# A change to a kernel

A Trainium2 kernel in raw Bass. Each change is traced through the code before it is run; then its result is given, and at the end why.

## The inputs

From the reference program:

~~~python
kernel_name = 'mk_xattn_seq_d1_seqx_r4_8c71c4'
~~~

The reference program's inputs, by name, type and shape:

~~~text
x: float32 [4, 512, 256]
ctx_1024: float32 [4, 1024, 256]
L0_xattn_sa_wq: float32 [256, 256]
L0_xattn_sa_bq: float32 [256]
L0_xattn_sa_wk: float32 [256, 256]
L0_xattn_sa_bk: float32 [256]
L0_xattn_sa_wv: float32 [256, 256]
L0_xattn_sa_bv: float32 [256]
L0_xattn_sa_wo: float32 [256, 256]
L0_xattn_sa_bo: float32 [256]
L0_xattn_ca_wq: float32 [256, 256]
L0_xattn_ca_bq: float32 [256]
L0_xattn_ca_wk: float32 [256, 256]
L0_xattn_ca_bk: float32 [256]
L0_xattn_ca_wv: float32 [256, 256]
L0_xattn_ca_bv: float32 [256]
L0_xattn_ca_wo: float32 [256, 256]
L0_xattn_ca_bo: float32 [256]
L0_xattn_ln1_g: float32 [256]
L0_xattn_ln1_b: float32 [256]
L0_xattn_ln2_g: float32 [256]
L0_xattn_ln2_b: float32 [256]
L0_xattn_ln3_g: float32 [256]
L0_xattn_ln3_b: float32 [256]
L0_xattn_router_w: float32 [256, 8]
L0_xattn_router_b: float32 [8]
L0_xattn_e_w1: float32 [8, 256, 1024]
L0_xattn_e_b1: float32 [8, 1024]
L0_xattn_e_w2: float32 [8, 1024, 256]
L0_xattn_e_b2: float32 [8, 256]
~~~

## The kernel

This version passes the check below. Parts that the changes do not touch are left out, as marked.

~~~python
import concourse.bass as bass
from concourse import mybir
from contextlib import ExitStack
F32 = mybir.dt.float32
BF16 = mybir.dt.bfloat16
I32 = mybir.dt.int32
U32 = mybir.dt.uint32
ACT = mybir.ActivationFunctionType
ALU = mybir.AluOpType
X = mybir.AxisListType.X
P = 128
B, S, SE, D = 4, 512, 1024, 256
H, HD = 16, 16
E, FF = 8, 1024
DC, FC = D // P, FF // P
QT, ET = S // P, SE // P
TT = B * QT
TOK = B * S
G = 4
UNITS = H // G
# ... lines 21 to 32 left out
CAP = TOK + P
ROW = D + 2
LAST_BATCH = TT - QT
# ... lines 36 to 40 left out
class Count:
    def __init__(self, per, ring=1):
        self.n, self.per, self.pad = 0, per, -per % ring
        self.taken = 0
        self.register, self.end = None, None
    def at(self, k=0):
        return self.n + k if self.register is None else self.register * (self.per + self.pad) + (self.n + k)
    def turns(self, of, amount, k=0):
        n = amount * (self.n // of + k)
        return n if self.register is None else self.register * (self.per // of * amount) + n
    def next(self):
        self.n += 1
        self.taken += 1
        if self.n == self.end:
            self.n += self.pad
            return 1 + self.pad
        return 1
    def enter(self, register):
        self.register, self.end = register, self.n + self.per
    def leave(self, runs):
        assert self.n == self.end + self.pad, (self.n, self.end, self.pad)
        self.n += (runs - 1) * (self.per + self.pad)
        self.register, self.end = None, None
def counted(ev):
# ... lines 65 to 75 stand in the diff
            ("stack", s) for s in range(SPLITS))
        per = {name: 0 for name in names}
        for ev in BODY:
            for name in counted(ev):
                per[name] += 1
        self.named = {name: Count(per[name], RING if name in ("v", "a") else 1) for name in names}
        self.v, self.a, self.step = self.named["v"], self.named["a"], self.named["step"]
        self.split, self.rows = self.named["split"], self.named["rows"]
        self.tile, self.pv = self.named["tile"], self.named["pv"]
        self.begun, self.unit = self.named["begun"], self.named["unit"]
        self.out, self.norm = self.named["out"], self.named["norm"]
        self.load_x, self.load_ctx, self.load_res = self.named["load_x"], self.named["load_ctx"], self.named["load_res"]
        self.stack = [self.named[("stack", s)] for s in range(SPLITS)]
        assert self.rows.per % AHEAD_ROWS == 0 and all(c.per % 2 == 0 for c in (self.split, self.tile, self.unit, self.pv))
    def do(self, step, ev, where):
        names = counted(ev)
        want = {name: self.named[name].taken + names.count(name) for name in names}
        step(ev, where)
        for name, n in want.items():
            while self.named[name].taken < n:
                self.named[name].next()
            assert self.named[name].taken == n, (ev, name)
# ... lines 98 to 102 left out
def walk(eng, c, step):
    for ev in START:
        c.do(step, ev, Where(None))
    with eng.Fori(0, LOOPED) as r:
        for x in c.named.values():
            x.enter(r)
        for ev in BODY:
            c.do(step, ev, Where(r))
    for x in c.named.values():
        x.leave(LOOPED)
    for ev in REST:
        c.do(step, ev, Where(None))
def max_steps(kind, u):
# ... lines 116 to 120 left out
    return tiles + [("max_parts", kind, u)]
def with_rows(items, after=2):
    out, due = [], []
    for it in items:
# ... lines 125 to 128 left out
        if it[0] == "max_parts":
            due.append((after, ("max_rows",) + it[1:]))
    return out + [e for _, e in due]
def score_steps(kind, u, kt):
    wide = 1 if kind or kt < 2 else 2 if kt == 2 else 4
    groups = [tuple(range(j, j + wide)) for j in range(0, G, wide)]
    return [("score", kind, u, kt, js, js == groups[-1]) for js in groups]
LEAD = 14
AHEAD = 6.0
def max_weight(ev):
    if ev[0] == "max_parts":
        return 2.0
    if ev[0] == "max_rows":
        return 0.5
    return 1.0 if ev[1] else 0.15 + len(ev[3]) * (ev[4] + 1) * P / 512
def attention_steps(units, pieces, maxima, held=3):
    seq = []
    weigh = None
    for n, (kind, u) in enumerate(units):
        turn = None
        for kt in range(ET if kind else QT):
            steps = score_steps(kind, u, kt)
            weight = (1.0 if kind else 1.0 - 0.2 * kt) * (4.0 / len(steps))
            for i, e in enumerate(steps):
                seq += [(x, 0) for x in pieces.get((n, kt, i), [])]
                seq.append((e, weight))
                if i == min(1, len(steps) - 1):
                    if turn and kt == 1:
                        seq.append((turn, 0))
                    if weigh:
                        seq += [(x, 0) for x in weigh]
                        if weigh[-1][0] == "o_out":
                            turn = ("o_turn",) + weigh[-1][1:]
            weigh = [("weigh", kind, u, kt)]
        weigh.append(("o_out", kind, u))
    own = maxima[:maxima.index(("max_rows", 1, 0))] if ("max_rows", 1, 0) in maxima else maxima
    t, starts = 0.0, []
    for e, x in seq:
        if e[0] == "score" and e[3] == 0 and e[4][0] == 0 and t > 0:
            starts.append((t, ("max_rows",) + e[1:3]))
        t += x
    cost = [max_weight(e) for e in maxima]
    upto = [sum(cost[:i + 1]) for i in range(len(cost))]
    due = [(max(s - AHEAD, 0.0), upto[maxima.index(e)]) for s, e in starts if e in own]
    due.append((t, upto[len(maxima) - held - 1]))
    out, now, cur, taken = [], 0.0, 0.0, 0
    for e, x in seq:
        if now > 0 and e[0] == "score" and e[3] == 0 and e[4][0] == 0 and ("max_rows",) + e[1:3] in own[taken:]:
            stop = taken + maxima[taken:].index(("max_rows",) + e[1:3]) + 1
            out += maxima[taken:stop]
            taken, cur = stop, max(cur, upto[stop - 1])
        out.append(e)
        rate = max((n - cur) / max(s - now, x, 1e-6) for s, n in due if n > cur or s == t)
        cur += max(rate, 0.0) * x
        now += x
        while taken < len(maxima) - held and upto[taken] <= cur + 1e-6:
            out.append(maxima[taken])
            taken += 1
    out += weigh + pieces.get("end", []) + maxima[taken:]
    return out + [("o_turn",) + weigh[-1][1:]]
SELF = [(0, u) for u in range(UNITS)]
CROSS = [(1, u) for u in range(UNITS)]
def fixed(b):
    return lambda r: b
SELF_IN = [("split", 0), ("split", 2), ("split", 1), ("split", 3), ("values", 0, 0), ("values", 0, 1)]
POS = {"q1": (0, 0, 0), "v3": (0, 1, 0), "att1": (0, 1, 0), "out1": (0, 2, 0), "stats1": (0, 2, 0), "k2": (0, 3, 0), "norm1": (0, 4, 0),
       "k3": (0, 5, 0), "turn1": (0, 6, 0), "route": (0, 7, 0), "bias": (2, 0, 0),
# ... lines 196 to 199 left out
def make_steps():
    first_max = with_rows([e for u in range(UNITS) for e in max_steps(0, u)])
    per_batch = [e for k, u in SELF + CROSS[1:] + CROSS[:1] for e in max_steps(k, u)]
    all_max = with_rows(max_steps(1, 0) + per_batch * (B - 1) + [e for u in range(1, UNITS) for e in max_steps(1, u)])
    per = len(per_batch) + len(SELF + CROSS)
    cut = len(max_steps(1, 0)) + 1 + LEAD
    start = [("load_x", fixed(0)), ("load_ctx", fixed(0)), ("load_res", fixed(0))] + SELF_IN + [("constants",), ("load_x", fixed(1))]
    early = len(max_steps(0, 0)) + 5
    start += first_max[:early] + [("rest_in",), ("add_bias",)]
    pieces = {(0, 1, 0): [("split", 4)], (0, 2, 0): [("split", 5)], (1, 0, 0): [("values", 1, 0)], (1, 2, 0): [("values", 1, 1)],
              (2, 0, 0): [("values", 1, 2)]}
# ... lines 211 to 219 stand in the diff
        def at(name):
            n, *rest = POS[name]
            return (n + (u1 if name in AFTER_SELF else 0), *rest)
# ... lines 223 to 236 stand in the diff
            put(*at("att0"), ("att_turn", 0))
            put(*at("out0"), ("out", 0))
            put(*at("stats0"), ("stats", 0), *loads["res"])
            put(*at("norm0"), ("norm", 0, s_tile, False))
            put(*at("turn0"), ("norm_turn", 0))
            put(*at("q0"), ("turned",), ("split", 8))
            put(*at("k0"), ("split", 4))
            put(*at("k1"), ("split", 5))
            if self_next:
                for name, e in (("s0", ("split", 0)), ("s2", ("split", 2)), ("s1", ("split", 1)), ("s3", ("split", 3)),
                                ("sv0", ("values", 0, 0)), ("sv1", ("values", 0, 1))):
                    put(*at(name), e)
            put(*at("v0"), ("values", 1, 0))
            put(*at("v1"), ("values", 1, 1))
            put(*at("v2"), ("values", 1, 2))
        else:
            put(0, 1, 2, ("split", 6))
            put(0, 2, 0, ("split", 7))
# ... lines 255 to 271 stand in the diff
def decoder_layer(nc, a, out):
    ctx = ExitStack()
    with ctx:
        def sb(name, shape, dt=F32):
            return ctx.enter_context(nc.sbuf_tensor(name, shape, dt))
        def sem(name):
            return ctx.enter_context(nc.semaphore(name))
        parts_dram = nc.dram_tensor("parts_scratch", (SPLITS, PARTS, P, S), BF16).ap()
        max_dram = nc.dram_tensor("max_scratch", (2, PARTS, G * S), BF16).ap()
        slots_dram = nc.dram_tensor("slots_in", (E * CAP, ROW), F32).ap()
        y_dram = nc.dram_tensor("token_out", (3 * TOK + P, D), F32).ap()
        x2_all = sb("x2_all", [P, TT, ROW])
        top_val = sb("top_val", [P, TT, 8])
# ... lines 285 to 288 left out
        token_i = sb("token_i", [P, TT], I32)
        big = [sb(f"stack_or_weights{i}", [P, 2, DC * FF]) for i in range(2)]
        w1 = [t[:, 0, :].rearrange("p (c n) -> p c n", c=DC) for t in big]
# ... lines 292 to 294 left out
        logits = sb("logits", [P, TT, E])
        ident = sb("ident", [P, P])
        ident_b = sb("ident_b", [P, P], BF16)
        ln_gb = sb("ln_gb", [P, 6, D])
        stats = sb("stats", [P, QT, 6])
# ... lines 300 to 303 left out
        v_bank = [ctx.enter_context(nc.psum_tensor(f"v_bank{i}", [P, 512], F32)) for i in range(RING)]
        a_bank = [ctx.enter_context(nc.psum_tensor(f"a_bank{i}", [P, 512], F32)) for i in range(RING)]
        o_bank = [ctx.enter_context(nc.psum_tensor(f"o_bank{i}", [P, 512], F32)) for i in range(2)]
# ... lines 307 to 311 left out
        route = sem("route")
# ... lines 313 to 326 left out
        o_out = sem("o_out")
# ... lines 328 to 337 left out
        def sba(name, shape, dt=F32):
            return att_ctx.enter_context(nc.sbuf_tensor(name, shape, dt))
        w = {n: sba("w_" + n, [P, DC, D]) for n in ("sa_wq", "sa_wk", "sa_wv", "sa_wo", "ca_wq", "ca_wk", "ca_wv", "ca_wo")}
        router_w = sba("w_router", [P, DC, E])
        bias = {n: sba("b_" + n, [P, DC]) for n in ("sa_bq", "sa_bk", "sa_bv", "ca_bq", "ca_bk", "ca_bv")}
# ... lines 343 to 345 left out
        xt = sba("xt", [P, DC, S])
        ctxt = sba("ctxt", [P, DC, SE])
        xres = sba("xres", [P, QT, D])
        parts = [sba(f"parts{i}", [P, PARTS, S], BF16) for i in range(2)]
        rest = [sba(f"rest{i}", [P, S]) for i in range(2)]
# ... lines 351 to 357 left out
        o_t = sba("o_t", [P, DC, S])
# ... lines 359 to 391 left out
        class Routing:
# ... lines 393 to 406 left out
            def choose(self, step):
# ... lines 408 to 411 left out
                step(vec.tensor_tensor(self.one_hot, self.idx_f.unsqueeze(3).to_broadcast([P, 2, n, E]),
                                       expert_no[:, :].unsqueeze(1).unsqueeze(1).to_broadcast([P, 2, n, E]), ALU.is_equal))
                step(vec.tensor_tensor(self.taken, self.one_hot[:, 0].rearrange("p t e -> p (t e)"),
                                       self.one_hot[:, 1].rearrange("p t e -> p (t e)"), ALU.add))
# ... lines 416 to 419 left out
            def place(self, step, bank):
# ... lines 421 to 423 left out
                step(vec.tensor_tensor_scan(out=self.running.rearrange("p e t -> p (e t)"), data0=self.segment.rearrange("p e t -> p (e t)"),
                                            data1=self.total.rearrange("p e t -> p (e t)"), initial=0.0, op0=ALU.mult, op1=ALU.add))
                step(vec.tensor_tensor(self.slot, self.running, self.total, ALU.subtract))
                step(vec.tensor_tensor(self.slot, self.slot, within, ALU.add))
                step(vec.tensor_tensor(self.slot, self.slot, expert_end[:, :].unsqueeze(2).to_broadcast([P, E, n]), ALU.add))
                step(vec.tensor_tensor(self.picked, self.one_hot, self.slot.rearrange("p e t -> p t e").unsqueeze(1).to_broadcast([P, 2, n, E]),
                                       ALU.mult),
                     vec.tensor_tensor(expert_end[:, :], expert_end[:, :], self.running[:, :, n - 1], ALU.add))
                step(vec.reduce_sum(self.slot_f, self.picked, X))
                vec.tensor_copy(x2_all[:, self.t0:self.t0 + n, D + 1], self.idx_f[:, 0, :]).then_inc(slots_ready, 1)
# ... lines 434 to 437 left out
        def _(sp):
# ... lines 439 to 446 left out
            for i, n in enumerate(("sa_bo", "ca_bo")):
                sp.dma_start(out_b[:, i, :], a[n].rearrange("(o n) -> o n", o=1).to_broadcast([P, D])).then_inc(const_in, 16)
            for i, n in enumerate(("ln1_g", "ln1_b", "ln2_g", "ln2_b", "ln3_g", "ln3_b")):
                sp.dma_start(ln_gb[:, i, :], a[n].rearrange("(o n) -> o n", o=1).to_broadcast([P, D])).then_inc(const_in, 16)
            sp.dma_start(router_b[:, :], a["router_b"].rearrange("(o n) -> o n", o=1).to_broadcast([P, E])).then_inc(const_in, 16)
# ... lines 452 to 455 left out
            def step(ev, where):
                k, args = ev[0], ev[1:]
                if k == "split":
# ... lines 459 to 465 left out
                    if c.pv.n:
                        sp.wait_ge(pv_done, c.pv.at(2))
# ... lines 468 to 471 left out
                elif k == "experts_in":
                    sp.wait_ge(pv_done, c.pv.at(2))
                    for i in range(2):
                        load_weights(sp, i, i)
                elif k == "max_rows":
                    kind, u = args
                    c.v.next()
                    i, n = c.rows.n % 2, c.rows.n % AHEAD_ROWS
                    c.rows.next()
                    sp.wait_ge(v_free, c.v.at(RING))
                    sp.dma_start(max_dram[i].rearrange("j (c t) -> (j c) t", t=P), max_t[:, :]).then_inc(maxt_out, 16)
                    sp.wait_ge(maxt_out, c.rows.at() * 16 + 16)
# ... lines 484 to 486 left out
        def _(pool):
            c = Counts()
            def step(ev, where):
                k, args = ev[0], ev[1:]
                if k == "stats":
                    c.out.next()
                if k == "load_x":
# ... lines 494 to 497 left out
                elif k == "load_ctx":
# ... lines 499 to 502 left out
                elif k == "constants":
# ... lines 504 to 511 left out
                    nc.gpsimd.iota(token_i[:, :], [[P, TT]], base=0, channel_multiplier=1).then_inc(const_made, 1)
# ... lines 513 to 526 left out
                    nc.gpsimd.memset(x2_all[:, TT - QT:TT, 0:D], 0.0).then_inc(const_made, 1)
                elif k == "place":
                    pool.wait_ge(slots_ready, 2)
                    pool.wait_ge(kept, c.norm.at())
                    for t in range(LAST_BATCH):
                        for kk in range(2):
                            pool.indirect_dma_start(out=slots_dram, out_offset=bass.IndirectOffsetOnAxis(ap=early.slot_i[:, kk, t:t + 1], axis=0),
                                                    in_=x2_all[:, t, :], in_offset=None).then_inc(scattered, 16)
                    pool.wait_ge(scattered, 16 * 2 * LAST_BATCH)
                elif k == "split":
# ... lines 537 to 539 left out
                    nc.gpsimd.tensor_tensor(parts[i][:, 2, :], rest[i][:, :], parts[i][:, 1, :], ALU.subtract).then_inc(split_done, 1)
                elif k == "rest_in":
                    pool.wait_ge(const_in, 16 * N_LOADS)
                elif k == "add_bias":
                    pool.wait_ge(x_in, c.load_res.at() * 16)
                    nc.gpsimd.tensor_tensor(xres[:, :, :], xres[:, :, :], out_b[:, 0:1, :].to_broadcast([P, QT, D]), ALU.add).then_inc(bias_added, 1)
                elif k == "norm" and not args[2]:
                    kind, tile = args[0], args[1](where.r)
                    yk = y[kind]
                    c.norm.next()
                    gam, bet = (ln_gb[:, 2 * kind + i:2 * kind + i + 1, :].to_broadcast([P, QT, D]) for i in range(2))
                    pool.wait_ge(centred, c.norm.at() * QT)
                    nc.gpsimd.tensor_tensor(yk[:, :, :], yk[:, :, :], gam, ALU.mult).then_inc(scaled, 1)
                    pool.wait_ge(scaled, c.norm.at())
                    nc.gpsimd.tensor_tensor(yk[:, :, :], yk[:, :, :], bet, ALU.add).then_inc(y_ready, 1)
                    pool.wait_ge(y_ready, c.norm.at())
                    pool.sem_inc(passed, 1)
                    dst = x2_all[:, bass.ds(tile * QT, QT), 0:D]
                    if kind:
                        nc.gpsimd.tensor_copy(dst, yk[:, :, :]).then_inc(kept, 1)
                    else:
                        nc.gpsimd.tensor_tensor(dst, yk[:, :, :], out_b[:, 1:2, :].to_broadcast([P, QT, D]), ALU.add).then_inc(kept, 1)
                elif k == "load_res":
                    pool.dma_start(xres[:, :, :], x_d[:, bass.ds(args[0](where.r) * QT, QT), :]).then_inc(x_in, 16)
                elif k == "stats":
                    pool.wait_ge(mean_ready, c.out.at())
                    pool.sem_inc(passed, 1)
                    nc.gpsimd.tensor_scalar(rstd[:, :], mv[:, :, 1], EPS, None, ALU.add).then_inc(pool_step, 1)
# ... lines 568 to 571 left out
        def _(pe):
# ... lines 573 to 584 left out
            def transpose_y(kind):
                for ch in range(DC):
# ... lines 587 to 593 left out
            def step(ev, where):
                k, args = ev[0], ev[1:]
                if k == "split":
                    s = args[0]
                    wname, src, _, ch, t0 = projection(s)
                    if s == 0:
                        pe.wait_ge(xt_in, c.load_x.at() * 16)
                    elif s == 4:
                        pe.wait_ge(ctx_in, c.load_ctx.at() * 16)
# ... lines 603 to 632 left out
                elif k == "max_rows":
                    bank, n = v_next()
                    c.rows.next()
                    pe.wait_ge(maxp_ready, c.rows.at())
# ... lines 637 to 639 left out
                elif k == "score":
                    kind, u, kt, js, last_of_tile = args
                    if kt == 0 and js[0] == 0:
                        pe.wait_ge(max_in[c.begun.n % AHEAD_ROWS], c.begun.turns(AHEAD_ROWS, 16, 1))
                    bank, inc = a_next()
                    q0 = 0 if kind else kt * P
                    n = S - q0
                    for i, j in enumerate(js):
                        lhs = k_stack[kind][0:KM, G * u + j, kt * P:(kt + 1) * P]
# ... lines 649 to 653 left out
                    if last_of_tile:
                        probs_ready.append(c.a.at(RING))
                elif k == "weigh":
                    kind, u, kt = args
                    o = o_bank[c.unit.n % 2]
                    q0 = 0 if kind else kt * P
                    if kt == 0:
                        pe.wait_ge(o_out, c.unit.at(1))
                    pe.wait_ge(a_free, probs_ready.pop(0))
                    for j in range(G):
                        last = nc.tensor.matmul(o[32 * j:32 * (j + 1), q0:S], v_ext[kind][:, kt, G * u + j, :], probs[c.pv.n % 2][:, j, q0:S],
                                                start=(kt == 0), stop=(kt == (ET if kind else QT) - 1))
                    last.then_inc(pv_done, 1)
                    c.pv.next()
                elif k == "o_turn":
                    bank, n = v_next()
                    pe.wait_ge(o_out, c.unit.at(2))
                    for q in range(QT):
                        last = nc.tensor.transpose(bank[:, q * P:(q + 1) * P], o_sb[(c.unit.n - 1) % 2][:, q * P:(q + 1) * P], ident[:, :])
                    last.then_inc(v_full, n)
                elif k == "att_turn":
                    pe.wait_ge(v_free, c.v.at(RING))
                    transpose_y(args[0])
                elif k == "out":
                    kind = args[0]
                    pe.wait_ge(a_free, c.a.at(RING))
                    for pair in range(QT // 2):
                        bank, n = v_next()
                        for i in range(2):
                            t = 2 * pair + i
                            for kk in range(DC):
                                last = nc.tensor.matmul(bank[:, i * D:(i + 1) * D], o_t[:, kk, t * P:(t + 1) * P],
                                                        w["ca_wo" if kind else "sa_wo"][:, kk, :], start=(kk == 0), stop=(kk == DC - 1))
                        last.then_inc(v_full, n)
                elif k == "norm_turn":
                    pe.wait_ge(y_ready, c.norm.at())
# ... lines 690 to 692 left out
                elif k == "turned":
                    pe.wait_ge(a_free, follow_up.pop())
                elif k == "constants":
                    pe.wait_ge(const_made, 13)
                    pe.wait_ge(const_cast, 1)
                elif k == "rest_in":
                    pe.wait_ge(const_in, 16 * N_LOADS)
                    pe.wait_ge(const_cast, CASTS)
                elif k == "cross_made":
                    pe.wait_ge(const_made, 17)
                elif k == "place":
                    bank, n = v_next()
                    pe.wait_ge(route, chosen(1))
                    early.rank(bank).then_inc(v_full, n)
                elif k == "route":
                    bank, n = v_next()
                    for q in range(QT):
                        for kk in range(DC):
                            last = nc.tensor.matmul(bank[:, q * E:(q + 1) * E], o_t[:, kk, q * P:(q + 1) * P], router_w[:, kk, :],
                                                    start=(kk == 0), stop=(kk == DC - 1))
# ... lines 713 to 716 left out
        def _(sc):
            sc.wait_ge(first_in, 16 * FIRST_LOADS)
            sc.sem_inc(a_free, RING)
            sc.sem_inc(o_out, 2)
# ... lines 721 to 726 left out
            def to_o_t(bname=None):
                for ch in range(DC):
# ... lines 729 to 731 left out
            def step(ev, where):
                k, args = ev[0], ev[1:]
# ... lines 734 to 742 left out
                elif k == "values":
# ... lines 744 to 747 left out
                elif k == "score":
                    kind, u, kt, js, last_of_tile = args
                    q0 = 0 if kind else kt * P
# ... lines 751 to 756 left out
                    if last_of_tile:
                        c.tile.next()
                elif k == "o_out":
                    sc.wait_ge(pv_done, c.pv.at(2))
                    nc.scalar.activation(o_sb[c.unit.n % 2][:, :], o_bank[c.unit.n % 2][:, :], ACT.Identity).then_inc(o_out, 1)
                    c.unit.next()
                elif k == "att_turn":
                    to_o_t("ca_bv" if args[0] else "sa_bv")
                elif k == "norm_turn":
# ... lines 766 to 768 left out
        def _(dve):
# ... lines 770 to 783 left out
            def route_step(*instructions):
                for ins in instructions:
                    ins.then_inc(route, 1)
                    routed[0] += 1
                dve.wait_ge(route, routed[0])
            def step(ev, where):
                k, args = ev[0], ev[1:]
                if k == "split":
# ... lines 792 to 794 left out
                    p, r = parts[c.split.n % 2], rest[c.split.n % 2]
                    c.split.next()
                    dve.wait_ge(high_done, c.split.at())
                    nc.vector.scalar_tensor_tensor(out=r[:, :], in0=bank[:, :], scalar=bias[bname][:, ch:ch + 1], in1=p[:, 0, :],
                                                   op0=ALU.add, op1=ALU.subtract).then_inc(v_free, n)
# ... lines 800 to 807 left out
                elif k == "max_parts":
# ... lines 809 to 812 left out
                    else:
                        own(nc.vector.tensor_scalar(max_q[:, :], raw[:, :, 0], -1.0, None, ALU.mult))
# ... lines 815 to 818 left out
                elif k == "max_rows":
                    bank, n = v_job()
                    c.rows.next()
                    dve.wait_ge(maxt_out, c.rows.at() * 16)
                    nc.vector.tensor_copy(max_t[:, :], bank[0:PARTS * G * QT, 0:P // 2].bitcast(BF16)).then_inc(v_free, n)
                elif k == "o_turn":
                    kind, u = args
                    if u == 0 and c.norm.n:
                        dve.wait_ge(kept, c.norm.at())
                    dve.wait_ge(v_free, c.v.at(RING))
                    bank, n = v_job()
                    heads = bank[:, :].rearrange("p (q h e) -> p q h e", q=QT, e=2 * HD)
                    own(nc.vector.reciprocal(recip[:, :, :], heads[:, :, :, HD]))
                    nc.vector.tensor_tensor(y[kind][:, :, G * HD * u:G * HD * (u + 1)].rearrange("p q (h d) -> p q h d", d=HD),
                                            heads[:, :, :, 0:HD], recip[:, :, :].unsqueeze(3).to_broadcast([P, QT, G, HD]),
                                            ALU.mult).then_inc(v_free, n)
                elif k == "out":
                    kind = args[0]
                    dve.wait_ge(*((kept, c.norm.at()) if kind else (bias_added, c.load_res.at())))
                    for pair in range(QT // 2):
                        bank, n = v_job()
                        old = x2_all[:, bass.ds(args[1](where.r) * QT + 2 * pair, 2), 0:D] if kind else xres[:, 2 * pair:2 * pair + 2, :]
                        nc.vector.tensor_tensor(y[kind][:, 2 * pair:2 * pair + 2, :], bank[:, :].rearrange("p (t d) -> p t d", d=D),
                                                old, ALU.add).then_inc(v_free, n)
                elif k == "stats":
                    kind = args[0]
                    dve.wait_ge(v_free, c.v.at(RING))
                    own(*[nc.vector.bn_stats(stats[:, q, :], y[kind][:, q, :]) for q in range(QT)])
                    dve.sem_inc(passed, 1)
                    c.out.next()
                    for q in range(QT):
                        ins = nc.vector.bn_aggr(mv[:, q, :], stats[:, q, :])
# ... lines 851 to 857 left out
                elif k == "norm":
                    kind = args[0]
                    c.norm.next()
                    dve.wait_ge(rstd_ready, c.norm.at())
                    for q in range(QT):
                        nc.vector.tensor_scalar(y[kind][:, q, :], y[kind][:, q, :], mv[:, q, 0:1], rstd[:, q:q + 1], ALU.subtract,
                                                ALU.mult).then_inc(centred, 1)
                    if args[2]:
                        yk, dst = y[kind], x2_all[:, args[1](None) * QT:(args[1](None) + 1) * QT, 0:D]
                        gam, bet = (ln_gb[:, 2 * kind + i:2 * kind + i + 1, :].to_broadcast([P, QT, D]) for i in range(2))
                        dve.wait_ge(centred, c.norm.at() * QT)
                        nc.vector.tensor_tensor(yk[:, :, :], yk[:, :, :], gam, ALU.mult).then_inc(scaled, 1)
                        dve.wait_ge(scaled, c.norm.at())
                        nc.vector.tensor_tensor(yk[:, :, :], yk[:, :, :], bet, ALU.add).then_inc(y_ready, 1)
                        dve.wait_ge(y_ready, c.norm.at())
                        if kind:
                            nc.vector.tensor_copy(dst, yk[:, :, :]).then_inc(kept, 1)
                        else:
                            nc.vector.tensor_tensor(dst, yk[:, :, :], out_b[:, 1:2, :].to_broadcast([P, QT, D]), ALU.add).then_inc(kept, 1)
                elif k == "constants":
# ... lines 878 to 882 left out
                elif k == "rest_in":
                    dve.wait_ge(const_in, 16 * N_LOADS)
                    nc.vector.tensor_copy(expert_no[:, :], expert_i[:, :]).then_inc(const_cast, 1)
                    nc.vector.tensor_copy(x2_all[:, :, D], token_i[:, :]).then_inc(const_cast, 1)
                    dve.wait_ge(const_cast, 6)
                    nc.vector.tensor_scalar(expert_row[:, :], expert_no[:, :], float(CAP), None, ALU.mult).then_inc(const_cast, 1)
                    nc.vector.tensor_scalar(expert_end[:, :], expert_no[:, :], float(CAP), None, ALU.mult).then_inc(const_cast, 1)
                    dve.wait_ge(const_cast, CASTS)
                elif k == "cross_made":
                    dve.wait_ge(const_made, 17)
                elif k == "choose":
                    dve.wait_ge(v_free, c.v.at(RING))
                    early.choose(route_step)
                    assert routed[0] == chosen(1)
                elif k == "place":
                    bank, n = v_job()
                    last = early.place(route_step, bank)
# ... lines 900 to 902 left out
                elif k == "route":
                    bank, n = v_job()
                    nc.vector.tensor_tensor(logits[:, bass.ds(args[0](where.r) * QT, QT), :], bank[:, 0:QT * E].rearrange("p (q e) -> p q e", e=E),
                                            router_b[:, :].unsqueeze(1).to_broadcast([P, QT, E]), ALU.add).then_inc(v_free, n)
# ... lines 907 to 913 left out
        x_col = sb("x_col", [P, DC, P])
# ... lines 915 to 920 left out
        late = Routing(sb("route_late", [P, QT * D]), TT - QT, TT)
# ... lines 922 to 928 left out
        shifted = sb("shifted", [P, TT, E])
        exps = sb("exps", [P, TT, E])
        second = sb("second", [P, TT])
        exp_sum = sb("exp_sum", [P, TT])
        prob_step = sb("prob_step", [P, TT])
        gelu_warm = sb("gelu_warm", [P, 1])
        top_w = sb("top_w", [P, 2, TT])
        y_got = sb("y_got", [P, TT, 2, D])
# ... lines 937 to 944 left out
        step_ready, w_ready = sem("step_ready"), sem("w_ready")
        counts_ready = sem("counts_ready")
        scattered_late = sem("scattered_late")
        x_in_slots = sem("x_in_slots")
        row_ready = sem("row_ready")
        t_full, xcol_ready = sem("t_full"), sem("xcol_ready")
        h_full, gelu_done = sem("h_full"), sem("gelu_done")
        y_full, y_evac, y_stored = sem("y_full"), sem("y_evac"), sem("y_stored")
        to_half, to_ready = sem("to_half"), sem("to_ready")
        got = [sem(f"got{n}") for n in range(TT // QT)]
# ... lines 955 to 960 stand in the diff
        h_bank = [a_bank[0], a_bank[1], a_bank[2], v_bank[0]]
        t_bank, y_bank = v_bank[1], v_bank[2]
        LAST = E // 2 - 1
        def expert_tiles(eng, e, body, row=None):
            first = eng.value_load(first_i[0:1, bass.ds(e, 1)], min_val=0, max_val=SLOT_TILES)
            count = eng.value_load(tiles_i[0:1, bass.ds(e, 1)], min_val=1, max_val=TOK // P)
            with eng.Fori(0, count) as i:
                g = nc.s_assert_within(eng.snap(first + i), 0, SLOT_TILES - 1,
                                       skip_runtime_bounds_check_because="all experts' tiles together are at most SLOT_TILES")
                if row is None:
                    body(g)
                else:
                    body(g, e * CAP + i * P)
            return first + count
        block = ctx.enter_context(nc.Block())
        @block.sync
        def _(sp):
            sp.dma_start(b1[:, :], a["e_b1"]).then_inc(moe_const, 16)
            sp.dma_start(b2[:, :, :], a["e_b2"].rearrange("(o e) n -> o e n", o=1).to_broadcast([P, E, D])).then_inc(moe_const, 16)
            sp.wait_ge(pads_ready, 1)
            sp.wait_ge(counts_ready, 1)
            for e in range(E):
                end = sp.value_load(end_i[0:1, e:e + 1], min_val=e * CAP, max_val=e * CAP + TOK)
                sp.dma_start(slots_dram[bass.ds(end, P), :], pad_rows[:, :]).then_inc(pads_out, 16)
# ... lines 985 to 1000 left out
            for k in range(2):
                g = nc.s_assert_within(sp.snap(first + count + k), 0, SLOT_TILES + 1,
                                       skip_runtime_bounds_check_because="all experts' tiles together are at most SLOT_TILES")
                load_tile(g, 0)
            sp.wait_ge(y_stored, (first + count) * 16)
            sp.sem_inc(passed, 1)
            y_view = y_dram.rearrange("(t p) d -> p t d", p=P)
            for n in range(TT // QT):
                for k in range(2):
                    sp.dma_start(y_got[:, n * QT:(n + 1) * QT, k, :], y_view[:, k * TT + n * QT:k * TT + (n + 1) * QT, :]).then_inc(got[n], 16)
            out_view = out.rearrange("(t p) d -> p t d", p=P)
            for n in range(TT // QT):
                sp.wait_ge(fin_ready, n + 1)
                sp.dma_start(out_view[:, n * QT:(n + 1) * QT, :], x2_all[:, n * QT:(n + 1) * QT, 0:D]).then_inc(out_done, 16)
            sp.wait_ge(out_done, 16 * TT // QT)
        @block.gpsimd
        def _(pool):
            nc.gpsimd.memset(pad_rows[:, :], 0.0).then_inc(moe_made, 1)
            nc.gpsimd.iota(pad_i[:, :], [[0, 1]], base=2 * TOK, channel_multiplier=1).then_inc(moe_made, 1)
            pool.wait_ge(moe_made, 2)
            nc.gpsimd.tensor_copy(pad_rows[:, D:D + 1], pad_i[:, :]).then_inc(pads_ready, 1)
            pool.wait_ge(slots_ready, 4)
            for t in range(TT - QT, TT):
                for k in range(2):
                    pool.indirect_dma_start(out=slots_dram, out_offset=bass.IndirectOffsetOnAxis(ap=late.slot_i[:, k, t - late.t0:t - late.t0 + 1], axis=0),
                                            in_=x2_all[:, t, :], in_offset=None).then_inc(scattered_late, 16)
            pool.wait_ge(scattered_late, 16 * 2 * QT)
            pool.wait_ge(counts_ready, 1)
            pool.sem_inc(counts_ready, 1)
            def tile(g):
                pool.wait_ge(to_ready, g + 1)
                pool.wait_ge(y_evac, g + 2)
                pool.sem_inc(passed, 1)
                pool.indirect_dma_start(out=y_dram, out_offset=bass.IndirectOffsetOnAxis(ap=to_i[:, 0:1], axis=0),
# ... lines 1035 to 1040 stand in the diff
            late.rank(v_bank[0]).then_inc(rank_full, 1)
            def transpose_row(g):
                pe.wait_ge(row_ready, g + 1)
                for c in range(DC):
                    last = nc.tensor.transpose(t_bank[:, c * P:(c + 1) * P], x_row[:, c * P:(c + 1) * P], ident[:, :])
                last.then_inc(t_full, 1)
            pe.wait_ge(counts_ready, 2)
            transpose_row(0)
            def tile(i, g):
                pe.wait_ge(xcol_ready, g + 1)
                for f in range(FC):
                    pe.wait_ge(gelu_done, g * FC + f + 1)
                    for c in range(DC):
                        last = nc.tensor.matmul(h_bank[f % HB][:, 0:P], w1[i][:, c, f * P:(f + 1) * P], x_col[:, c, :],
                                                start=(c == 0), stop=(c == DC - 1))
# ... lines 1056 to 1067 left out
        def _(sc):
# ... lines 1069 to 1086 left out
            for n in range(TT // QT):
# ... lines 1088 to 1090 left out
                for q in range(QT):
                    t = n * QT + q
                    nc.scalar.activation(x2_all[:, t, 0:D], x2_all[:, t, 0:D], ACT.Identity, bias=shift_m[:, q:q + 1],
                                         scale=rstd[:, q:q + 1]).then_inc(normed, 1)
        @block.vector
        def _(dve):
            dve.sem_inc(y_evac, 1)
            nc.vector.memset(ones_f[:, :], 1.0).then_inc(route, 1)
            done = [chosen(1) + placed(1) + 1]
            def step(*instructions):
                for ins in instructions:
                    ins.then_inc(route, 1)
                    done[0] += 1
                dve.wait_ge(route, done[0])
            late.choose(step)
            assert done[0] == chosen(2)
            dve.wait_ge(rank_full, 1)
            late.place(step, v_bank[0]).then_inc(slots_ready, 1)
            step(nc.vector.tensor_tensor(tiles_f[:, :], expert_end[:, :], expert_row[:, :], ALU.subtract),
                 nc.vector.tensor_copy(end_i[:, :], expert_end[:, :]))
            step(nc.vector.tensor_scalar(tiles_f[:, :], tiles_f[:, :], float(P - 1), None, ALU.add))
# ... lines 1112 to 1115 left out
            step(nc.vector.tensor_tensor_scan(out=tiles_run[:, :], data0=ones_f[:, :], data1=tiles_f[:, :], initial=0.0,
                                              op0=ALU.mult, op1=ALU.add))
            step(nc.vector.tensor_tensor(first_f[:, :], tiles_run[:, :], tiles_f[:, :], ALU.subtract))
            nc.vector.tensor_copy(first_i[:, :], first_f[:, :]).then_inc(counts_ready, 1)
            step(nc.vector.tensor_tensor(shifted[:, :, :], logits[:, :, :], top_val[:, :, 0:1].to_broadcast([P, TT, E]), ALU.subtract))
# ... lines 1121 to 1124 left out
            step(nc.vector.tensor_tensor(prob_step[:, :], second[:, :], exp_sum[:, :], ALU.mult))
            nc.vector.tensor_tensor(prob_step[:, :], prob_step[:, :], exp_sum[:, :], ALU.subtract).then_inc(step_ready, 1)
            dve.wait_ge(w_ready, 1)
            step(nc.vector.tensor_scalar(top_w[:, 1, :], prob_step[:, :], 1.0, None, ALU.add))
            step(nc.vector.reciprocal(top_w[:, 0, :], top_w[:, 1, :]))
            step(nc.vector.tensor_tensor(top_w[:, 1, :], top_w[:, 0, :], prob_step[:, :], ALU.mult))
            dve.wait_ge(counts_ready, 2)
            def copy_column(g):
                dve.wait_ge(t_full, g + 1)
                nc.vector.tensor_copy(x_col[:, :, :], t_bank[:, 0:D].rearrange("p (c t) -> p c t", c=DC)).then_inc(xcol_ready, 1)
# ... lines 1135 to 1142 left out
            with dve.Fori(0, E // 2) as pair:
                for i in range(2):
                    e = 2 * pair + i
                    def tile(g):
# ... lines 1147 to 1151 left out
                        nc.vector.tensor_scalar(to_f[:, :], if_second, expert_no[:, bass.ds(e, 1)], float(TOK), ALU.not_equal, ALU.mult).then_inc(to_half, 1)
                        dve.wait_ge(to_half, g + 1)
                        dve.sem_inc(passed, 1)
                        nc.vector.tensor_tensor(to_i[:, :], to_f[:, :], token, ALU.add).then_inc(to_ready, 1)
                        dve.wait_ge(y_full, g + 1)
                        nc.vector.tensor_tensor(y_row[:, :], y_bank[:, 0:D], b2[:, bass.ds(e, 1), :].rearrange("p o d -> p (o d)"),
                                                ALU.add).then_inc(y_evac, 1)
# ... lines 1159 to 1165 left out
            def combine(n):
                ts = range(n * QT, (n + 1) * QT)
                dve.wait_ge(got[n], 32)
                for k in range(2):
                    fstep(*[nc.vector.scalar_tensor_tensor(out=x2_all[:, t, 0:D], in0=y_got[:, t, k, :], scalar=top_w[:, k, t:t + 1],
                                                           in1=x2_all[:, t, 0:D], op0=ALU.mult, op1=ALU.add) for t in ts])
                fstep(*[nc.vector.bn_stats(stats[:, t % QT, :], x2_all[:, t, 0:D]) for t in ts])
                if n:
                    dve.wait_ge(normed, n * QT)
                fstep(*[nc.vector.bn_aggr(mv[:, t % QT, :], stats[:, t % QT, :]) for t in ts])
                nc.vector.tensor_scalar(rstd[:, :], mv[:, :, 1], EPS, None, ALU.add).then_inc(var_ready, 1)
            def invert(n):
                dve.wait_ge(root_ready, n + 1)
                fstep(nc.vector.reciprocal(rstd[:, :], rstd[:, :]))
                nc.vector.scalar_tensor_tensor(out=shift_m[:, :], in0=mv[:, :, 0], scalar=-1.0, in1=rstd[:, :], op0=ALU.mult,
                                               op1=ALU.mult).then_inc(move_ready, 1)
                dve.wait_ge(move_ready, n + 1)
            def stretch(n):
                x2 = x2_all[:, n * QT:(n + 1) * QT, 0:D]
                dve.wait_ge(normed, (n + 1) * QT)
                fstep(nc.vector.tensor_tensor(x2, x2, ln_gb[:, 4:5, :].to_broadcast([P, QT, D]), ALU.mult))
# ... lines 1187 to 1194 stand in the diff
    "ln1_g", "ln1_b", "ln2_g", "ln2_b", "ln3_g", "ln3_b", "router_w", "router_b", "e_w1", "e_b1", "e_w2", "e_b2"]
def kernel(**inputs):
    import numpy as _np
    import concourse.bacc as _bacc
    from concourse import mybir as _mybir
    from concourse.bass_utils import run_bass_kernel_spmd as _run
    given = {k.replace("L0_xattn_", ""): _np.asarray(v) for k, v in inputs.items()}
    x = given["x"].reshape(TOK, D)
    given["x"], given["xT"] = x, x.T
    given["ctxT"] = given.pop("ctx_1024").reshape(B * SE, D).T
# ... lines 1205 to 1215 left out
~~~

## The check

Each version is built for the chip and then run in the instruction-level simulator with its race detector on. The run must end, and the outputs must be finite and agree with the reference within bounds. A version can fail by a data race, a semaphore race, a deadlock, NaN or inf, wrong values, a read of memory that it has not written, or a refusal by the build. The simulator fills memory that was never written with NaN and refuses most reads of bytes that still belong to an earlier tile.

## Change 1, to the kernel above

~~~diff
--- before.py
+++ after.py
@@ -65,11 +65,15 @@
     k = ev[0]
     if k == "split":
         return ["v", "split", ("stack", ev[1])]
-    return {"values": ["a"], "max": ["v"], "max_parts": ["step"] * 4, "max_rows": ["v", "rows"],
-            "score": ["a"] + (["tile"] if k == "score" and ev[5] else []) + (["begun"] if k == "score" and ev[3] == 0 and ev[4][0] == 0 else []), "weigh": ["pv"], "o_out": ["unit"], "o_turn": ["v", "step"],
-            "att_turn": ["a"] * DC, "norm_turn": ["a"] * DC, "out": ["v"] * (QT // 2), "stats": ["out"] + ["step"] * (2 * QT - 1),
-            "norm": ["norm"], "route": ["v"], "add_bias": [], "load_x": ["load_x"],
-            "load_ctx": ["load_ctx"], "load_res": ["load_res"], "turned": [], "experts_in": [], "constants": [], "rest_in": [], "cross_made": [], "choose": [], "place": ["v"]}[k]
+    if k == "score":
+        kt, heads, last_of_tile = ev[3:]
+        return ["a"] + (["tile"] if last_of_tile else []) + (["begun"] if kt == 0 and heads[0] == 0 else [])
+    if k in ("turned", "add_bias", "experts_in", "constants", "rest_in", "cross_made", "choose"):
+        return []
+    return {"values": ["a"], "max": ["v"], "max_parts": ["step"] * 4, "max_rows": ["v", "rows"], "weigh": ["pv"],
+            "o_out": ["unit"], "o_turn": ["v", "step"], "att_turn": ["a"] * DC, "norm_turn": ["a"] * DC,
+            "out": ["v"] * (QT // 2), "stats": ["out"] + ["step"] * (2 * QT - 1), "norm": ["norm"], "route": ["v"], "place": ["v"],
+            "load_x": ["load_x"], "load_ctx": ["load_ctx"], "load_res": ["load_res"]}[k]
 class Counts:
     def __init__(self):
         names = ("v", "a", "split", "rows", "tile", "pv", "begun", "unit", "out", "norm", "step", "load_x", "load_ctx", "load_res") + tuple(
@@ -211,9 +215,9 @@
     start += attention_steps(SELF, pieces, first_max[early:], held=0)
     start += [("cross_made",), ("att_turn", 0), ("split", 0), ("out", 0), ("stats", 0), ("load_res", fixed(1)), ("split", 2), ("norm", 0, fixed(0), True), ("norm_turn", 0), ("turned",),
               ("split", 8), ("split", 1), ("split", 3), ("values", 0, 0), ("values", 0, 1)] + all_max[:cut]
-    def run(kinds, maxima, before, after_self, nxt, self_next, c_tile, s_tile, loads):
-        units = CROSS[:1] + (SELF if kinds else []) + CROSS[1:]
-        u1 = 1 + (UNITS if kinds else 0)
+    def run(with_self, maxima, self_next, c_tile, s_tile, loads):
+        units = CROSS[:1] + (SELF if with_self else []) + CROSS[1:]
+        u1 = 1 + (UNITS if with_self else 0)
         p = {}
         def put(n, kt, i, *e):
             p.setdefault((n, kt, i), []).extend(e)
@@ -223,14 +227,13 @@
         put(*at("q1"), ("split", 9))
         put(*at("v3"), ("values", 1, 3))
         put(*at("att1"), *loads["x"])
-        if before:
-            put(*at("att1"), ("att_turn", 1))
-            put(*at("out1"), ("out", 1, c_tile))
-            put(*at("stats1"), ("stats", 1))
-            put(*at("norm1"), ("norm", 1, c_tile, False))
-            put(*at("turn1"), ("norm_turn", 1))
-            put(*at("route"), ("turned",), ("route", c_tile))
-        if kinds:
+        put(*at("att1"), ("att_turn", 1))
+        put(*at("out1"), ("out", 1, c_tile))
+        put(*at("stats1"), ("stats", 1))
+        put(*at("norm1"), ("norm", 1, c_tile, False))
+        put(*at("turn1"), ("norm_turn", 1))
+        put(*at("route"), ("turned",), ("route", c_tile))
+        if with_self:
             put(*at("k2"), ("split", 6))
             put(*at("k3"), ("split", 7), *loads["ctx"])
             put(*at("bias"), ("add_bias",))
@@ -255,17 +258,17 @@
             put(0, 2, 2, ("experts_in",))
             put(1, 1, 0, ("choose",))
             put(1, 3, 0, ("place",))
-        return attention_steps(units, p, maxima, held=3 if kinds else 0)
-    body = run(True, all_max[cut:cut + per], True, True, True, True,
+        return attention_steps(units, p, maxima, held=3 if with_self else 0)
+    body = run(True, all_max[cut:cut + per], True,
                lambda r: (B - 1) - r * (B - 1),
                lambda r: r + 1,
                {"x": [("load_x", lambda r: r + 2)], "ctx": [("load_ctx", lambda r: r + 1)], "res": [("load_res", lambda r: r + 2)]})
     assert all_max[cut:cut + per] == all_max[cut + per:cut + 2 * per]
     at = cut + 2 * per
     end = at + per
-    rest = run(True, all_max[at:end], True, True, True, False, fixed(1), fixed(3),
+    rest = run(True, all_max[at:end], False, fixed(1), fixed(3),
                {"x": [], "ctx": [("load_ctx", fixed(3))], "res": []})
-    rest += run(False, all_max[end:], True, False, False, False, fixed(2), None, {"x": [], "ctx": [], "res": []})
+    rest += run(False, all_max[end:], False, fixed(2), None, {"x": [], "ctx": [], "res": []})
     rest += [("att_turn", 1), ("out", 1, fixed(3)), ("stats", 1), ("norm", 1, fixed(3), True), ("norm_turn", 1), ("turned",), ("route", fixed(3))]
     return start, body, rest
 START, BODY, REST = make_steps()
@@ -955,6 +958,7 @@
         fin_step = sem("fin_step")
         var_ready, root_ready = sem("var_ready"), sem("root_ready")
         move_ready, normed = sem("move_ready"), sem("normed")
+        stretched = sem("stretched")
         fin_ready = sem("fin_ready")
         out_done = sem("out_done")
         HB = 4
@@ -1035,6 +1039,12 @@
                                         in_=y_row[:, :], in_offset=None).then_inc(y_stored, 16)
             with pool.Fori(0, E) as e:
                 expert_tiles(pool, e, tile)
+            for n in range(TT // QT - 1):
+                x2 = x2_all[:, n * QT:(n + 1) * QT, 0:D]
+                pool.wait_ge(normed, (n + 1) * QT)
+                nc.gpsimd.tensor_tensor(x2, x2, ln_gb[:, 4:5, :].to_broadcast([P, QT, D]), ALU.mult).then_inc(stretched, 1)
+                pool.wait_ge(stretched, n + 1)
+                nc.gpsimd.tensor_tensor(x2, x2, ln_gb[:, 5:6, :].to_broadcast([P, QT, D]), ALU.add).then_inc(fin_ready, 1)
         @block.tensor
         def _(pe):
             pe.wait_ge(route, chosen(2))
@@ -1187,8 +1197,6 @@
                 nc.vector.tensor_tensor(x2, x2, ln_gb[:, 5:6, :].to_broadcast([P, QT, D]), ALU.add).then_inc(fin_ready, 1)
             for n in range(TT // QT):
                 combine(n)
-                if n:
-                    stretch(n - 1)
                 invert(n)
             stretch(TT // QT - 1)
 _INS = ["x", "xT", "ctxT"] + [f"{k}_{n}" for k in ("sa", "ca") for n in ("wq", "bq", "wk", "bk", "wv", "bv", "wo", "bo")] + [
~~~

### Trace

1. The hunks in order.
- `counted`: the `score` case and the empty cases move above the dictionary. It touches the event-to-counter lists.
- `make_steps`: `run` loses `before`, `after_self` and `nxt`; `kinds` becomes `with_self`; `if before:` goes. Three calls change.
- Semaphores: `stretched = sem("stretched")` is new.
- GpSimd, second block: after the expert loop there is a loop over n = 0, 1, 2. It multiplies and adds `ln_gb` rows 4 and 5 into `x2_all` in place, with waits on `normed` and `stretched` and an increment of `fin_ready`.
- Vector, second block: `stretch(n - 1)` is removed from the final loop; `stretch(TT // QT - 1)` stays.

2. `counted`. Is the `score` unpacking the same? The event is `("score", kind, u, kt, js, last)`, so `ev[3:]` is kt, js, last, which are the former ev[3], ev[4], ev[5]. `score` gives `a`, plus `tile` if last, plus `begun` at kt 0 and first head 0, as before. The empty kinds are turned, add_bias, experts_in, constants, rest_in, cross_made and choose: the same seven. `place` keeps `["v"]`, and `stats` and `norm` keep theirs. The lists are equal.

3. `run`. The old positional values were (True, maxima, True, True, True, True, ...), then (True, maxima, True, True, True, False, ...), then (False, maxima, True, False, False, False, ...). `before` was True in all three, so the unconditional puts add the same events in the same order. `self_next` was the sixth value: True, False, False. The new calls pass True, False, False. The printed body from `units` to `return attention_steps` uses neither `after_self` nor `nxt`. START, BODY and REST therefore come out the same, so all counters and loop turns are unchanged.

4. Operands of the new GpSimd instructions. `x2` is [128, 4, 256] fp32 in SBUF, and `ln_gb[:, 4:5, :].to_broadcast([P, QT, D])` is SBUF too. The earlier `norm` step on the same engine uses this form with `yk` and `gam`. The Trainium skill's GPSIMD page bars that engine from PSUM, and nothing here is PSUM. `ln_gb` was loaded under `const_in`, which GpSimd awaited in `rest_in`; nothing printed in the second block writes it.

5. Multiply to add on GpSimd. The add reads what the multiply wrote. The multiply increments `stretched` once, and `pool.wait_ge(stretched, n + 1)` waits for 1, 2, 3 on the three trips. Only GpSimd increments that semaphore. The dependency closes at that wait.

6. Who writes `x2_all` before the GpSimd multiply? ScalarE runs four activations per n, each `.then_inc(normed, 1)`, in place on the same tile. `pool.wait_ge(normed, (n + 1) * QT)` waits for 4, 8, 12. ScalarE is strict FIFO by the skill, and only it is shown incrementing `normed`, so value 8 means the two tiles 0 and 1 are complete. The `combine` writes of tile n precede the activations through `root_ready` and `move_ready` (the ScalarE wait lines are left out). Tile n is not touched by Vector afterwards, as `combine(n + 1)` works on other t. The data into the multiply is ordered.

7. Removed block: which waits went with `stretch(n - 1)` for n = 1, 2, 3? It held `dve.wait_ge(normed, (n + 1) * QT)`, that is `normed >= n*QT` when called with n - 1. Did that protect `rstd`, `mv` or `shift_m` before the next overwrite? In `combine(n)`, `if n: dve.wait_ge(normed, n * QT)` stands before `bn_aggr` and before the write of `rstd`, and `invert(n)` writes `shift_m` later on the same queue. For n = 1 it waits 4, for n = 3 it waits 12. The earlier activations have finished reading, so this protection remains. `stats` is only read by Vector, and `fstep` holds each step.

8. Deadlock? GpSimd reaches its new loop after the expert loop has issued its stores; `y_stored` rises from those DMAs without GpSimd. SP then loads `y_got`, Vector combines, ScalarE raises `normed`, and GpSimd proceeds. Nothing in that chain waits for `fin_ready` except SP, after it has issued all loads. No cycle.

9. `fin_ready`, the semaphore SP waits on. The lines are `sp.wait_ge(fin_ready, n + 1)` followed by the store of tile n. Formerly Vector alone incremented it, in order 0, 1, 2, 3. Now GpSimd increments for tiles 0, 1, 2, and Vector, in the remaining `stretch(3)`, increments for tile 3. Can the fourth increment arrive before the third? Vector's path to it: `combine(3)` waits `normed >= 12`, `invert(3)`, then `normed >= 16`, the multiply through `fstep`, and the add with `.then_inc(fin_ready, 1)`. No line there waits on `stretched` or on `fin_ready`. ScalarE's activations of tile 3 depend on Vector through `var_ready` and `move_ready`; the printed ScalarE lines contain no wait on GpSimd, and `stretched` is awaited only by GpSimd itself in the printed text.

10. A run with numbers. GpSimd has finished tiles 0 and 1, so `fin_ready` is 2, and is in the multiply or add of tile 2, released by `normed` 12. Vector, released by the same 12, goes through `combine(3)`, `invert(3)` and `stretch(3)` and increments: `fin_ready` becomes 3. SP's `wait_ge(fin_ready, 3)` passes and it stores tile 2 while GpSimd may still be writing it. The wait for 3 can thus be met by GpSimd's third or Vector's increment. The waits for 1 and 2 have the same fault: Vector's increment is also unordered with GpSimd's first and second.

11. Does timing close it? The skill puts GpSimd at about 2x Vector's time for two-input work, and each GpSimd pass covers 1024 elements twice. Vector may often be later, as it does `combine(3)` first, but a likely order is not an ordering edge. The final wait for 4 needs all four increments and is sound. A resulting early store of tile 2 would also be a data race, but the cause met first is the shared semaphore with increments from two unordered engines.

12. Weighing. The refactor hunks are neutral, the operands legal, and the new in-place accesses ordered by `normed` and `stretched`. The fault is `fin_ready`: two engines increment it with no order between them, and SP's waits for 1 to 3 count on one order. It is present on every schedule as an unordered pair, so a detector of orderings should report it even if values come out right. The data race on tile 2 follows from it and ranks second. The forecast is a semaphore race.

Verdict before the run: it fails with a semaphore race (chance of passing: 5 in 100).

### Result

The version failed with a semaphore race.

~~~text
SemaphoreRace: DVE (I-11791) increments semaphore 183:fin_ready from 3 to 4 and is not ordered after SP (I-10786)'s wait for it >= 1, which can be met by Pool (I-10881) (incremented it to 1) and also by this update: on hardware the wait may pass after either.
~~~

## Trying a fix

Steps 9 and 10 found this fault: the message's DVE increment from 3 to 4 is `stretch(3)`, and Pool's increment to 1 is tile 0's. One repair is to order Vector's increment after Pool's three. A wait in `stretch` does this and leaves SP's loop unchanged.

~~~diff
--- before.py
+++ after.py
@@ -1195,4 +1195,5 @@
                 dve.wait_ge(normed, (n + 1) * QT)
                 fstep(nc.vector.tensor_tensor(x2, x2, ln_gb[:, 4:5, :].to_broadcast([P, QT, D]), ALU.mult))
+                dve.wait_ge(fin_ready, n)
                 nc.vector.tensor_tensor(x2, x2, ln_gb[:, 5:6, :].to_broadcast([P, QT, D]), ALU.add).then_inc(fin_ready, 1)
             for n in range(TT // QT):
~~~

`stretch` now runs only with n = 3, so Vector waits for `fin_ready` 3, which only Pool's increments can supply. Its own increment is then ordered after every increment that SP's waits for 1 to 3 count. A deadlock is the new risk: Pool's third trip needs `normed` 12, released after `invert(2)`, before the new wait, so no cycle forms. A hidden fault in left-out ScalarE lines remains possible but unlikely. Chance of passing: 93 in 100.

The patched version passed the check.

The pass confirms that Vector's increment, held behind Pool's three, clears the semaphore race, and that the new wait causes no deadlock in the simulator; the patched version was not run on a chip. The patch cures the fault. It gives up one overlap: Vector's last add for tile 3 cannot start before GpSimd's add for tile 2 is complete.

## Why change 1 failed

The deciding rule is the check's own: an increment that a wait did not count, and that could meet the wait in place of one it counted, must be ordered after that wait, or after the increments that the wait counted. Vector's update was ordered after neither. Before the change Vector alone made all four increments, in its queue's order, so SP's counts named the tiles.

A chip can be harmed: the Trainium skill's architecture page says that engines run in parallel and synchronize only through semaphores. With GpSimd's count at 2 and Vector's update next, SP could store tile 2 before GpSimd's add is done (not run).

The trace in hindsight. The forecast before the first run was right, and steps 9 and 10 decided it. Step 10's remark that "The waits for 1 and 2 have the same fault" covers the wait that the message names. Steps 6 and 9 rest partly on left-out ScalarE lines, and the message agrees that no order exists. The early store of tile 2 is a consequence that the message does not report. The patched version rules it out, because `fin_ready` at 3 then means three GpSimd adds. Its pass also supports steps 2, 3, 5 and 8 in the simulator.

To carry over. When part of a loop's work moves to another engine, check each semaphore the moved and the remaining work both increment. If a wait takes their sum to name an order, give each engine its own semaphore, or order each update that the wait does not count after that wait or after the increments that it counts.
